# A change to a kernel

A Trainium2 kernel in raw Bass. Each change is traced through the code before it is run; then its result is given, and at the end why.

## The inputs

From the reference program:

~~~python
kernel_name = 'mk_early_fusion_d2_tok_img256_r4_63069a'
~~~

The reference program's inputs, by name, type and shape:

~~~text
x: float32 [8, 64, 64, 64]
txt: float32 [8, 128, 64]
L0_tok_Wq: float32 [64, 64]
L0_tok_bq: float32 [64]
L0_tok_Wk: float32 [64, 64]
L0_tok_bk: float32 [64]
L0_tok_Wv: float32 [64, 64]
L0_tok_bv: float32 [64]
L0_tok_Wo: float32 [64, 64]
L0_tok_bo: float32 [64]
L0_attn_Win: float32 [64, 64]
L0_attn_bin_: float32 [64]
L0_attn_Wout: float32 [64, 64]
L0_attn_bout: float32 [64]
L0_attn_A: float32 [4, 64, 64]
L0_attn_Bm: float32 [4, 64, 64]
L0_attn_Cm: float32 [4, 64, 64]
L0_attn_Dm: float32 [4, 64, 64]
L0_ffn_attention_mask: float32 [8, 1, 1, 1024]
L0_ffn_wr: float32 [64, 1]
L0_ffn_br: float32 [1]
L0_ffn_w1: float32 [64, 256]
L0_ffn_b1: float32 [256]
L0_ffn_w2: float32 [256, 64]
L0_ffn_b2: float32 [64]
L1_attn_Wq: float32 [64, 256]
L1_attn_Wk: float32 [64, 256]
L1_attn_Wv: float32 [64, 256]
L1_attn_Wo: float32 [256, 64]
L1_attn_bo: float32 [64]
L1_ffn_Wr: float32 [64, 64]
L1_ffn_br: float32 [64]
L1_ffn_W1: float32 [64, 64, 128]
L1_ffn_b1: float32 [64, 128]
L1_ffn_W2: float32 [64, 128, 64]
L1_ffn_b2: float32 [64, 64]
~~~

## The kernel

This version passes the check below. Parts that the changes do not touch are left out, as marked.

~~~python
import numpy as np
import concourse.bass as bass
from concourse import mybir
from contextlib import ExitStack
F32 = mybir.dt.float32
BF16 = mybir.dt.bfloat16
I32 = mybir.dt.int32
U32 = mybir.dt.uint32
ALU = mybir.AluOpType
ACT = mybir.ActivationFunctionType
AX = mybir.AxisListType
B, D, IMG = 8, 64, 64
GS, NH = 8, 8
WIN = (IMG // GS) ** 2
KWIN = GS * GS
TXT = 128
T = WIN + TXT
TOK = B * T
PAIRS = B // 2
CHUNKS = WIN // 2
CK = 16
L = T // CK
NPAIR = L // 2
SSM_LAYERS = 4
EPS = 1e-5
HID = 4 * D
CAP = T // 2 - 1
AH, AD = 8, 32
HALF = T // 2
TILES = TOK // HALF
UNIT = 4 * HALF
UNITS = 6 * B
E, EH = 64, 128
EW = EH + D
BLK = 64
NBLK = (2 * TOK + E * (BLK - 1)) // BLK // 8 * 8 + 8
GB = 8
GROUPS = NBLK // GB
SLOTS = NBLK * BLK
WTOK = [("ident", 128), ("tok_WqT", 128), ("tok_Wk", 128), ("tok_WvT", 128), ("tok_WoT", 128),
        ("tok_bq", 1), ("tok_bk", 1), ("tok_bv", 1), ("tok_bo", 1), ("headsel", 16), ("headsel8", 8), ("mean", 1)]
WA = [("A", 64), ("AT", 64), ("BB", 128), ("C", 64)]
WSSM = [("WinT", 128), ("bin", 64), ("WoutT", 128), ("bout", 64)] + [(f"DT{l}", 128) for l in range(SSM_LAYERS)]
WFFN = [("wr", 64), ("br", 1), ("w1", HID), ("b1", 2), ("w2", 128), ("b2", 64), ("sameb", 128), ("isck", CK)]
WEXP = [("Wo", 2 * D), ("bo", D), ("Wr", E), ("rbr", E)]
WMOE = [("b2", D), ("before_e", E), ("upto_e", E), ("iota_m", NBLK), ("steps", TOK // BLK), ("ones", 128)]
WBIT = [("before", 128), ("ones_b", 128), ("iota_e", E)]
def offsets(cols):
    at, out = 0, {}
    for name, n in cols:
        out[name] = (at, n)
        at += n
    return out, at
def build(nc, d, out, stage=9):
    with ExitStack() as ctx:
        def sb(name, shape, dt=F32):
            return ctx.enter_context(nc.sbuf_tensor(name, shape, dt))
        def sem(name):
            return ctx.enter_context(nc.semaphore(name))
        def packed(name, cols, parts=128):
            at, n = offsets(cols)
            t = sb("w_" + name, [parts, n])
            return t, (lambda key: t[:, at[key][0]:at[key][0] + at[key][1]])
        bank = [ctx.enter_context(nc.psum_tensor(f"bank{i}", [128, 512], F32)) for i in range(8)]
        img_tok = nc.dram_tensor("tokens_in", (B, T, D), F32, kind="Internal").ap()
        w_tok, wt = packed("tok", WTOK)
# ... lines 67 to 69 left out
        ident = wt("ident")
        def wa(key, l):
            at, n = offsets(WA)[0][key]
            return w_a[:, l, at:at + n]
        big = sb("big", [128, 3 * IMG * IMG])
        pixels = [big[:, IMG * IMG * u:IMG * IMG * (u + 1)] for u in range(3)]
        xw = [sb(f"windows{u}", [128, WIN, KWIN]) for u in range(2)]
        xT = [sb(f"xT{u}", [128, CHUNKS * 128]) for u in range(2)]
        q_mean = sb("q_mean", [128, PAIRS, WIN])
        heads = sb("heads", [128, 6 * 512])
        q_head = heads[:, 0:1024].rearrange("p (n j) -> p n j", j=16)
        qk_sb = heads[:, 1024:2048]
        qb_sb = sb("qb_sb", [128, 8])
        sT_sb = sb("sT_sb", [128, CHUNKS, 16])
        sc_sb = sb("sc_sb", [128, 8, 64])
# ... lines 85 to 88 left out
        cx_sb = heads[:, 2048:2560].rearrange("p (n h) -> p n h", h=8)
        vm_sb = heads[:, 2560:3072].rearrange("p (n h) -> p n h", h=8)
        ctx_sb = sb("ctx_sb", [128, WIN])
        hT_sb = sb("hT_sb", [128, WIN])
        hn_sb = sb("hn_sb", [64, PAIRS, 128])
        Z = sb("Z", [64, SSM_LAYERS, L, 65])
        pw = sb("pw", [64, 6, SSM_LAYERS, 2, 64])
        R = sb("R", [64, SSM_LAYERS, 4, L])
        KZ = sb("KZ", [128, SSM_LAYERS, 2 * L])
        WS = sb("WS", [128, SSM_LAYERS, NPAIR, 64])
# ... lines 99 to 124 left out
        XS = sb("XS", [64, 4, B, CK])
        x2 = over(0, [128, L, D])
        G = over(0, [128, 2, 2, NPAIR * 128])
# ... lines 128 to 132 left out
        earlier = sb("earlier", [128, L, T], BF16)
# ... lines 134 to 141 left out
        QT = over(3, [128, 2, 2, T])
        KT = over(3, [128, 2, 2, 4, T])
        V = over(4, [HALF, 2, 2, AH, AD + 1])
        S = over(5, [HALF, 3, UNIT])
        S_max = over(1, [HALF, 3, 4])
        PT = over(4, [HALF, 2, UNIT])
# ... lines 148 to 153 left out
        x_slots = nc.dram_tensor("x_slots", (SLOTS, D), F32, kind="Internal").ap()
        y_slots = nc.dram_tensor("y_slots", (SLOTS, D), F32, kind="Internal").ap()
# ... lines 156 to 169 left out
        OH = over(4, [128, 3, L, E], BF16)
# ... lines 171 to 181 left out
        def wb(key):
            at, n = offsets(WBIT)[0][key]
            return w_bit[:, at:at + n]
        def we(key):
            at, n = offsets(WEXP)[0][key]
            return w_exp[:, at:at + n]
        s = {n: sem(n) for n in """wssm_in txt_in consts_set dve_own cbar_ps pow_ps pow_ready z_ps z_ready mt_ps mt_ready r_ps r_ready
            xw_ready q_ready qp_ps qhead_ready qk_ps qk_ready qb_ready xT_ps xT_ready sT_ps sT_ready sc_ps centered
            exped probs pT_ps pT_ready cx_ps cx_ready v_ps ctx_ready o_ps hT_ready hn_ps hn_ready ln_centered
            ln_squared ln_var ln_rstd u_ready uT_ps uTa_ready uTb_ready lin_ps f_ps x_copied xs_ready c_ps y_ready
            gelu_ready hLb_ready wout_ps h_ready ff1_ps ff1_ready ff2_ps wexp_ready wall_ps wall_ready x3_ready xN_ps
# ... lines 193 to 202 left out
        xs = [sem(f"pixels{p}_in") for p in range(PAIRS)]
        LATE = 16 * (6 if stage >= 5 else 4)
        LEVELS = [(2, 1, 1), (4, 2, 2), (8, 4, 4), (12, 8, 4), (24, 12, 12), (48, 24, 24)]
        AT = {m: i for i, (m, _, _) in enumerate(LEVELS)}
        WROW = 2 * L
        def nat(m, l):
            return wa("A", l) if m == 1 else pw[:, AT[m], l, 0, :]
        def tra(m, l):
            return wa("AT", l) if m == 1 else pw[:, AT[m], l, 1, :]
        def flat(t):
            return t[:, :, :].rearrange("p i h -> p (i h)")
        def half_bank(t, k):
            return t[:, 0:8, :] if k == 0 else t[:, 8:L, :]
        def bank_tokens(k, two):
            n = 8 if k == 0 else L - 8
            return bank[two + k][:, 0:64 * n].rearrange("p (i h) -> p i h", h=D)
        def mt_bank(l):
            return 1 + 2 * (l % 3)
        def rows(k):
            return 8 if k == 0 else L - 8
        def unit_shape(n):
            return (4, HALF) if n % 3 == 0 else (2, T)
        def unit_of(n):
            slot = n % 6
            return 4 * (slot // 3) + (0, 0, 2)[slot % 3], int(slot % 3 > 0)
        def tokens_of(k):
            return xN[:, :, :, 4 * k:4 * k + 4].rearrange("p b k i -> p (b k) i")
        block = ctx.enter_context(nc.Block())
        @block.sync
        def _(sp):
            sp.dma_start(w_tok[:, :], d["w_tok"]).then_inc(s["first_in"], 16)
            sp.dma_start(w_a[:, :, :], d["w_a"]).then_inc(s["first_in"], 16)
            for p in range(PAIRS):
                if p >= 3:
                    sp.wait_ge(s["xw_ready"], 8 * (p - 2))
                sp.dma_start(pixels[p % 3][:, :], d["x"][2 * p:2 * p + 2].rearrange("b c w h -> (b c) (w h)"))\
                    .then_inc(xs[p], 16)
            sp.dma_start(img_tok[:, WIN:T, :], d["txt"]).then_inc(s["txt_in"], 16)
            sp.dma_start(w_ssm[:, :], d["w_ssm"]).then_inc(s["wssm_in"], 16)
            sp.dma_start(w_ffn[:, :], d["w_ffn"]).then_inc(s["ffn_in"], 16)
            sp.dma_start(earlier[:, :, :], d["earlier"]).then_inc(s["ffn_in"], 16)
            for p in range(PAIRS):
                sp.wait_ge(s["hn_ready"], p + 1)
                sp.dma_start(img_tok[2 * p:2 * p + 2, 0:WIN, :].rearrange("b n c -> n b c"),
                             hn_sb[:, p, :].rearrange("n (b c) -> n b c", b=2)).then_inc(s["res_out"], 16)
            sp.wait_ge(s["res_out"], 16 * PAIRS)
            sp.wait_ge(s["txt_in"], 16)
            sp.dma_start(flat(hL), img_tok.rearrange("b (k i) h -> (b k) (i h)", i=L)).then_inc(s["res_in"], 16)
            if stage >= 4:
# ... lines 252 to 293 left out
            if stage <= 3:
                sp.wait_ge(s["h2_ready"] if stage == 3 else s["h_ready"] if stage == 2 else s["res_in"], 1 if stage > 1 else 16)
                sp.dma_start(out.rearrange("b (k i) h -> (b k) (i h)", i=L), flat(hL)).then_inc(s["out_done"], 16)
                sp.wait_ge(s["out_done"], 16)
        @block.gpsimd
        def _(pool):
            pool.memset(zero[:, :], 0.0).then_inc(s["zero_set"], 1)
            pool.memset(pT_sb[:, :, :, :], 0.0).then_inc(s["consts_set"], 1)
            pool.memset(KZ[:, :, :], 0.0).then_inc(s["consts_set"], 1)
            pool.memset(XS[:, :, :, :], 0.0).then_inc(s["consts_set"], 1)
            pool.memset(mhalf[:, :], -0.5).then_inc(s["consts_set"], 1)
            for p in range(PAIRS):
                pool.wait_ge(xs[p], 16)
                if p >= 2:
                    pool.wait_ge(s["sT_ps"], p - 1)
                    pool.wait_ge(s["q_ready"], p - 1)
                for gw in range(8):
                    pool.tensor_copy(xw[p % 2][:, 8 * gw:8 * gw + 8, :].rearrange("p gh (r s) -> p gh r s", r=GS),
                                     pixels[p % 3][:, 512 * gw:512 * gw + 512].rearrange("p (r gh s) -> p gh r s", r=GS, gh=8))\
                        .then_inc(s["xw_ready"], 1)
            pool.wait_ge(s["consts_set"], 4)
            if stage < 2:
                return
            def inv_std(n):
                pool.wait_ge(s["ln_var"], n + 1)
                pool.tensor_tensor(rstd[:, :], ln_v[:, :], mhalf[:, 0:L], ALU.pow).then_inc(s["ln_rstd"], 1)
            inv_std(0)
            pool.wait_ge(s["ln_centered"], 1)
            pool.wait_ge(s["wssm_in"], 16)
            pool.tensor_tensor(flat(hL).rearrange("p (i h) -> p i h", h=D), hL[:, :, :],
                               ws("bout").unsqueeze(1).broadcast_to([128, L, D]), ALU.add).then_inc(s["hLb_ready"], 1)
            for n in range(1, 6):
                inv_std(n)
            if stage < 3:
                return
            inv_std(6)
            pool.wait_ge(s["x2_ready"], 1)
            pool.tensor_tensor(hs[:, :, :], hL[:, :, :], x2[:, :, :], ALU.add).then_inc(s["hx_ready"], 1)
            if stage < 4:
                return
            inv_std(7)
            pool.memset(KT[:, :, :, :, :], 0.0).then_inc(s["ones_set"], 1)
            pool.memset(V[:, :, :, :, AD:AD + 1], 1.0).then_inc(s["ones_set"], 1)
            pool.wait_ge(s["res_in"], 32)
            pool.wait_ge(s["late_in"], LATE)
            pool.tensor_tensor(hN[:, :, :], hN[:, :, :], we("bo")[0:HALF, :].unsqueeze(1).broadcast_to([HALF, TILES, D]),
                               ALU.add).then_inc(s["hb_ready"], 1)
            if stage < 5:
                return
            inv_std(8)
            pool.wait_ge(s["h3_ready"], B)
            pool.wait_ge(s["ln_rstd"], 9)
            pool.memset(xT_sb[64:65, :, :], 1.0).then_inc(s["moe_consts"], 1)
            pool.wait_ge(s["slots_zeroed"], 16)
            pool.wait_ge(s["addr_ready"], 1)
            for k in range(2):
                for i in range(L):
                    pool.indirect_dma_start(x_slots, bass.IndirectOffsetOnAxis(addr[:, k, i:i + 1], 0), x4[:, i, :], None)\
                        .then_inc(scattered[(12 * k + i) // 4], 16)
            pool.wait_ge(s["y_stored"], 1)
            for i in range(L):
                for k in range(2):
                    pool.indirect_dma_start(y_back[:, k, i, :], None, y_slots, bass.IndirectOffsetOnAxis(addr[:, k, i:i + 1], 0))\
                        .then_inc(gathered[i // 2], 16)
        @block.scalar
        def _(act):
            copy = nc.scalar.copy
            for n in range(len(LEVELS)):
                act.wait_ge(s["pow_ps"], n + 1)
                copy(pw[:, n, :, :, :].rearrange("p l a n -> p (l a n)"), bank[0][0:64, :]).then_inc(s["pow_ready"], 1)
            def x_blocks(p):
                for g in range(CHUNKS // 4):
                    act.wait_ge(s["xT_ps"], 8 * p + g + 1)
                    if p >= 2:
                        act.wait_ge(s["cx_ps"], p - 1)
                    copy(xT[p % 2][:, 512 * g:512 * g + 512], bank[g % 2][:, :]).then_inc(s["xT_ready"], 1)
            x_blocks(0)
            for p in range(PAIRS):
                act.wait_ge(s["qk_ps"], p + 1)
                if p:
                    act.wait_ge(s["sT_ps"], p)
                copy(qk_sb[:, 0:512], bank[4][:, :])
                copy(qk_sb[:, 512:1024], bank[5][:, :]).then_inc(s["qk_ready"], 1)
                if p + 1 < PAIRS:
                    x_blocks(p + 1)
                act.wait_ge(s["centered"], p + 1)
                nc.scalar.activation(pr_sb[:, :, :], sc_sb[:, :, :], ACT.Exp, scale=float(D // NH) ** -0.5)\
                    .then_inc(s["exped"], 1)
                act.wait_ge(s["cx_ps"], p + 1)
                if p:
                    act.wait_ge(s["v_ps"], p)
                for b in range(2):
                    for k in range(2):
                        last = copy(cx_sb[64 * b:64 * b + 64, 32 * k:32 * k + 32, :],
                                    bank[2 + k][64 * b:64 * b + 64, :].rearrange("p (n b h) -> p n b h", b=2, h=8)[:, :, b, :])
                last.then_inc(s["cx_ready"], 1)
                act.wait_ge(s["hn_ps"], p + 1)
                copy(hn_sb[:, p, :], bank[6][0:64, 256:384]).then_inc(s["hn_ready"], 1)
            if stage < 2:
                return
            def squares(n, src):
                act.wait_ge(s["ln_centered"], n + 1)
                nc.scalar.activation(sq[:, :, :], src, ACT.Square).then_inc(s["ln_squared"], 1)
            def u_blocks(r):
                act.wait_ge(s["uT_ps"], r + 1)
                copy(uT[:, 0:512], bank[0][:, :]).then_inc(s["uTa_ready"], 1)
# ... lines 400 to 428 left out
            def query(b):
                act.wait_ge(s["QKV_ps"], 3 * b + 1)
                nc.scalar.activation(QT[:, b % 2, :, :].rearrange("p m t -> p (m t)"), bank[0][:, 0:2 * T], ACT.Copy,
                                     scale=float(AD) ** -0.5).then_inc(s["Q_ready"], 1)
# ... lines 433 to 485 left out
        def _(dve):
            done = [0]
            def link(ins):
                done[0] += 1
                ins.then_inc(s["dve_own"], 1)
                dve.wait_ge(s["dve_own"], done[0])
# ... lines 492 to 494 left out
            for l in range(SSM_LAYERS):
                copy(Z[:, l, 0, 0:64], ident[0:64, 0:64])
            dve.wait_ge(s["cbar_ps"], 1)
            copy(Z[:, :, 0, 64], bank[7][0:64, 0:SSM_LAYERS]).then_inc(s["z_ready"], 1)
            for n, m in enumerate((1, 2, 4, 8)):
                k = min(m, L - m)
                dve.wait_ge(s["z_ps"], n + 1)
                for l in range(SSM_LAYERS):
                    ins = copy(Z[:, l, m:m + k, :], bank[1 + l][0:64, 0:65 * k].rearrange("p (j n) -> p j n", n=65))
                ins.then_inc(s["z_ready"], 1)
            dve.wait_ge(s["z_ready"], 5)
            copy(R[:, :, 0, :], Z[:, :, :, 64]).then_inc(s["r_ready"], 1)
            def mt_copies(l):
                dve.wait_ge(s["mt_ps"], l + 1)
                k = mt_bank(l)
                for half in range(2):
                    q = slice(64 * half, 64 * half + 64)
                    odd = 1 - half
                    copy(WS[q, l, 0:4, :], bank[k][q, :].rearrange("p (j a n) -> p j a n", a=2, n=64)[:, :, odd, :])
                    copy(WS[q, l, 4:6, :], bank[k + 1][q, 0:256].rearrange("p (j a n) -> p j a n", a=2, n=64)[:, :, odd, :])
                    ins = copy(KZ[q, l, L + half:2 * L - 1 + half], bank[k + 1][q, 256:256 + L - 1])
                ins.then_inc(s["mt_ready"], 1)
            dve.wait_ge(s["consts_set"], 4)
            for l in range(SSM_LAYERS):
                mt_copies(l)
            for k in range(1, 4):
                dve.wait_ge(s["r_ps"], k)
                copy(R[:, :, k, :], bank[7][0:64, 0:SSM_LAYERS * L].rearrange("p (l j) -> p l j", j=L)).then_inc(s["r_ready"], 1)
            def means(p):
                for gw in range(8):
                    dve.wait_ge(s["xw_ready"], 8 * p + gw + 1)
                    ins = red(q_mean[:, p, :].rearrange("p (g w c) -> p g c w", g=4, w=2)[:, gw // 2, 4 * (gw % 2):4 * (gw % 2) + 4, :],
                              xw[p % 2][:, 8 * gw:8 * gw + 8, :].rearrange("p (c w) k -> p c w k", w=2), AX.X, ALU.add)
                link(ins)
                ts(q_mean[:, p, :], q_mean[:, p, :], 1.0 / KWIN, None, ALU.mult).then_inc(s["q_ready"], 1)
            means(0)
            for p in range(PAIRS):
                dve.wait_ge(s["qp_ps"], p + 1)
                nc.vector.scalar_tensor_tensor(
                    q_head[:, :, :], bank[6][:, 0:WIN].unsqueeze(2).broadcast_to([128, WIN, 16]), wt("tok_bq"),
                    wt("headsel").unsqueeze(1).broadcast_to([128, WIN, 16]), ALU.add, ALU.mult).then_inc(s["qhead_ready"], 1)
                dve.wait_ge(s["qk_ps"], p + 1)
                copy(qb_sb[:, :], bank[6][:, 64:72]).then_inc(s["qb_ready"], 1)
                dve.wait_ge(s["sT_ps"], p + 1)
                for w in range(2):
                    for k in range(2):
                        ins = copy(sT_sb[64 * w:64 * w + 64, 16 * k:16 * k + 16, :],
                                   bank[2 + k][64 * w:64 * w + 64, :].rearrange("p (c w j) -> p c w j", w=2, j=16)[:, :, w, :])
                ins.then_inc(s["sT_ready"], 1)
                dve.wait_ge(s["sc_ps"], p + 1)
                dve.wait_ge(s["qb_ready"], p + 1)
                link(tt(sc_sb[:, :, :], bank[5][:, :].rearrange("p (g k) -> p g k", k=64),
                        qb_sb[:, :].unsqueeze(2).broadcast_to([128, 8, 64]), ALU.add))
                link(red(mx_sb[:, :], sc_sb[:, :, :], AX.X, ALU.max))
                tt(sc_sb[:, :, :], sc_sb[:, :, :], mx_sb[:, :].unsqueeze(2).broadcast_to([128, 8, 64]), ALU.subtract)\
                    .then_inc(s["centered"], 1)
                dve.wait_ge(s["exped"], p + 1)
                link(red(sm_sb[:, :], pr_sb[:, :, :], AX.X, ALU.add))
                link(nc.vector.reciprocal(sm_sb[:, :], sm_sb[:, :]))
                tt(pr_sb[:, :, :], pr_sb[:, :, :], sm_sb[:, :].unsqueeze(2).broadcast_to([128, 8, 64]), ALU.mult)\
                    .then_inc(s["probs"], 1)
                dve.wait_ge(s["pT_ps"], p + 1)
                if p:
                    dve.wait_ge(s["cx_ps"], p)
                for w in range(2):
                    ins = copy(pT_sb[64 * w:64 * w + 64, :, w, :],
                               bank[7][64 * w:64 * w + 64, :].rearrange("p (c j) -> p c j", j=16))
                ins.then_inc(s["pT_ready"], 1)
                if p + 1 < PAIRS:
                    means(p + 1)
                dve.wait_ge(s["v_ps"], p + 1)
                link(tt(vm_sb[:, :, :], bank[4][:, :].rearrange("p (n h) -> p n h", h=8),
                        wt("headsel8").unsqueeze(1).broadcast_to([128, WIN, 8]), ALU.mult))
                link(red(ctx_sb[:, :], vm_sb[:, :, :], AX.X, ALU.add))
                ts(ctx_sb[:, :], ctx_sb[:, :], wt("tok_bv"), None, ALU.add).then_inc(s["ctx_ready"], 1)
                dve.wait_ge(s["o_ps"], p + 1)
                link(ts(ctx_sb[:, :], bank[6][:, 128:192], wt("tok_bo"), None, ALU.add))
                order = "p (g c w) -> p g c w"
                tt(hT_sb[:, :].rearrange(order, g=4, w=2), ctx_sb[:, :].rearrange(order, g=4, w=2),
                   q_mean[:, p, :].rearrange("p (g w c) -> p g c w", g=4, w=2), ALU.add).then_inc(s["hT_ready"], 1)
            if stage < 2:
                return
            def norm(n, src, dst, then):
                link(red(ln_s[:, :], src, AX.X, ALU.add))
                link(ts(ln_m[:, :], ln_s[:, :], 1.0 / D, None, ALU.mult))
                tt(xc[:, :, :], src, ln_m[:, :].unsqueeze(2).broadcast_to([128, L, D]), ALU.subtract)\
                    .then_inc(s["ln_centered"], 1)
                dve.wait_ge(s["ln_squared"], n + 1)
                link(red(ln_q[:, :], sq[:, :, :], AX.X, ALU.add))
                ts(ln_v[:, :], ln_q[:, :], 1.0 / D, EPS, ALU.mult, ALU.add).then_inc(s["ln_var"], 1)
                dve.wait_ge(s["ln_rstd"], n + 1)
                dve.wait_ge(s["ln_centered"], n + 1)
                tt(dst, xc[:, :, :], rstd[:, :].unsqueeze(2).broadcast_to([128, L, D]), ALU.mult).then_inc(s[then], 1)
            def u_blocks(r):
                dve.wait_ge(s["uT_ps"], r + 1)
                copy(uT[:, 512:768], bank[1][:, 0:256]).then_inc(s["uTb_ready"], 1)
# ... lines 591 to 664 left out
            def value(b):
                dve.wait_ge(s["QKV_ps"], 3 * b + 3)
                copy(V[:, b % 2, :, :, 0:AD], bank[0][0:HALF, :].rearrange("p (a h d) -> p a h d", a=2, h=AH))\
                    .then_inc(s["V_ready"], 1)
# ... lines 669 to 792 left out
        def _(pe):
            def mm(out, lhsT, rhs, start=True, stop=True, **kw):
                return nc.tensor.matmul(out, lhsT, rhs, start=start, stop=stop, **kw)
            def transpose(out, in_, n):
                return nc.tensor.transpose(out, in_, ident[0:n, 0:n])
# ... lines 798 to 801 left out
            def level(n):
                m, a, b = LEVELS[n]
                if n:
                    pe.wait_ge(s["pow_ready"], n)
                for l in range(SSM_LAYERS):
                    mm(bank[0][0:64, 128 * l:128 * l + 64], tra(a, l), nat(b, l))
                    ins = mm(bank[0][0:64, 128 * l + 64:128 * l + 128], nat(b, l), tra(a, l))
                ins.then_inc(s["pow_ps"], 1)
            def extend(n):
                m = 1 << n
                k = min(m, L - m)
                pe.wait_ge(s["z_ready"], n + 1)
                for l in range(SSM_LAYERS):
                    ins = mm(bank[1 + l][0:64, 0:65 * k], nat(m, l), Z[:, l, 0:k, :])
                ins.then_inc(s["z_ps"], 1)
            for n in range(4):
                level(n)
                extend(n)
            level(4)
            pe.wait_ge(s["z_ready"], 5)
            for l in range(SSM_LAYERS):
                if l == 3:
                    pe.wait_ge(s["mt_ready"], 1)
                k = mt_bank(l)
                mm(bank[k][:, :], wa("BB", l), Z[:, l, 0:8, 0:64])
                mm(bank[k + 1][:, 0:256], wa("BB", l), Z[:, l, 8:12, 0:64])
                mm(bank[k + 1][:, 256:256 + L - 1], wa("BB", l), Z[:, l, 0:L - 1, 64]).then_inc(s["mt_ps"], 1)
            level(5)
            pe.wait_ge(s["pow_ready"], 6)
            for k in range(1, 4):
                pe.wait_ge(s["r_ready"], k)
                for l in range(SSM_LAYERS):
                    ins = mm(bank[7][0:64, L * l:L * l + L], nat(48, l), R[:, l, k - 1, :])
                ins.then_inc(s["r_ps"], 1)
            def chunk(p, c):
                return xw[p % 2][:, 2 * c:2 * c + 2, :].rearrange("p n k -> p (n k)")
            def x_blocks(p):
                for g in range(CHUNKS // 4):
                    pe.wait_ge(s["xw_ready"], 8 * p + g + 1)
                    n = 8 * p + g
                    if n >= 2:
                        pe.wait_ge(s["xT_ready"], n - 1)
                    for k in range(4):
                        ins = transpose(bank[g % 2][:, 128 * k:128 * k + 128], chunk(p, 4 * g + k), 128)
                    ins.then_inc(s["xT_ps"], 1)
            x_blocks(0)
            for p in range(PAIRS):
                pe.wait_ge(s["q_ready"], p + 1)
                if p:
                    pe.wait_ge(s["hn_ready"], p)
                    pe.wait_ge(s["hT_ready"], p)
                mm(bank[6][:, 0:WIN], wt("tok_WqT"), q_mean[:, p, :]).then_inc(s["qp_ps"], 1)
                pe.wait_ge(s["qhead_ready"], p + 1)
                if p:
                    pe.wait_ge(s["centered"], p)
                    pe.wait_ge(s["ctx_ready"], p)
                qh = q_head[:, :, :].rearrange("p n j -> p (n j)")
                mm(bank[4][:, :], wt("tok_Wk"), qh[:, 0:512])
                mm(bank[5][:, :], wt("tok_Wk"), qh[:, 512:1024])
                for g in range(4):
                    for w in range(2):
                        ins = mm(bank[6][:, 64 + 2 * g + w:65 + 2 * g + w], qh[:, 128 * (2 * g + w):128 * (2 * g + w) + 128],
                                 wt("tok_bk"))
                ins.then_inc(s["qk_ps"], 1)
                pe.wait_ge(s["qk_ready"], p + 1)
                if p:
                    pe.wait_ge(s["cx_ready"], p)
                for c in range(CHUNKS):
                    ins = mm(bank[2 + c // 16][:, 32 * (c % 16):32 * (c % 16) + 32], chunk(p, c),
                             qk_sb[:, :].rearrange("p (g w c j) -> p g c w j", g=4, w=2, c=8)[:, c // 8, c % 8])
                ins.then_inc(s["sT_ps"], 1)
                pe.wait_ge(s["sT_ready"], p + 1)
                for g in range(4):
                    ins = transpose(bank[5][:, 128 * g:128 * g + 128],
                                    sT_sb[:, 8 * g:8 * g + 8, :].rearrange("p c j -> p (c j)"), 128)
                ins.then_inc(s["sc_ps"], 1)
                if p + 1 < PAIRS:
                    x_blocks(p + 1)
                pe.wait_ge(s["probs"], p + 1)
                for g in range(4):
                    ins = transpose(bank[7][:, 128 * g:128 * g + 128],
                                    pr_sb[:, 2 * g:2 * g + 2, :].rearrange("p w k -> p (w k)"), 128)
                ins.then_inc(s["pT_ps"], 1)
                pe.wait_ge(s["pT_ready"], p + 1)
                pe.wait_ge(s["xT_ready"], 8 * (p + 1))
                for c in range(CHUNKS):
                    ins = mm(bank[2 + c // 16][:, 32 * (c % 16):32 * (c % 16) + 32],
                             xT[p % 2][:, 128 * c:128 * c + 128], pT_sb[:, c, :, :].rearrange("p w j -> p (w j)"))
                ins.then_inc(s["cx_ps"], 1)
                pe.wait_ge(s["cx_ready"], p + 1)
                mm(bank[4][:, :], wt("tok_WvT"), cx_sb[:, :, :].rearrange("p n h -> p (n h)")).then_inc(s["v_ps"], 1)
                pe.wait_ge(s["ctx_ready"], p + 1)
                mm(bank[6][:, 128:192], wt("tok_WoT"), ctx_sb[:, :]).then_inc(s["o_ps"], 1)
                pe.wait_ge(s["hT_ready"], p + 1)
                transpose(bank[6][0:64, 256:384], hT_sb[:, :], 128).then_inc(s["hn_ps"], 1)
            if stage < 2:
                return
            def u_blocks(r, src):
                for j in range(NPAIR):
                    ins = transpose(bank[j // 4][:, 128 * (j % 4):128 * (j % 4) + 128],
                                    src[:, 2 * j:2 * j + 2, :].rearrange("p i h -> p (i h)"), 128)
                ins.then_inc(s["uT_ps"], 1)
            def u(j):
                return uT[:, 128 * j:128 * j + 128]
            def project(w):
                for j in range(NPAIR):
                    ins = mm(bank[2 + j // 4][:, 128 * (j % 4):128 * (j % 4) + 128], u(j), w)
                return ins
# ... lines 910 to 912 left out
            pe.wait_ge(s["uTb_ready"], 1)
            pe.wait_ge(s["wssm_in"], 16)
            project(ws("WinT")).then_inc(s["lin_ps"], 1)
            pe.wait_ge(s["u_ready"], 2)
            u_blocks(1, hs)
            pe.wait_ge(s["mt_ready"], 4)
            pe.wait_ge(s["r_ready"], 4)
            for l in range(SSM_LAYERS):
                pe.wait_ge(s["uTa_ready"], l + 2)
                pe.wait_ge(s["uTb_ready"], l + 2)
# ... lines 923 to 984 left out
            def tokens(b):
                return xN[:, b, :, :].rearrange("p k i -> p (k i)")
# ... lines 987 to 1062 left out
            def blocks64(src, then):
                for i in range(L):
                    ins = transpose(bank[i // 4][0:64, 128 * (i % 4):128 * (i % 4) + 128], src[:, i, :], 128)
                ins.then_inc(s[then], 1)
# ... lines 1067 to 1118 left out
DEBUG_STAGE = 9
# ... lines 1120 to 1127 left out
def _diag2(m):
    out = np.zeros((128, 128), np.float32)
    out[:64, :64] = m
    out[64:, 64:] = m
    return out
def _twice(v):
    return np.concatenate([v, v], axis=0)
def _row(v, parts=128):
    return np.broadcast_to(np.reshape(v, (1, -1)), (parts, v.size))
# ... lines 1137 to 1184 left out
def kernel(**inputs):
# ... lines 1186 to 1191 left out
    for name, v in feeds.items():
        v = np.ascontiguousarray(v)
        arrays[f"in_{name}"] = v
        args[name] = nc.dram_tensor(f"in_{name}", v.shape, mybir.dt.from_np(v.dtype), kind="ExternalInput").ap()
    out = nc.dram_tensor("out_0", (B, T, D), F32, kind="ExternalOutput").ap()
# ... lines 1197 to 1200 left out
~~~

## The check

Each version is built for the chip and then run in the instruction-level simulator with its race detector on. The run must end, and the outputs must be finite and agree with the reference within bounds. A version can fail by a data race, a semaphore race, a deadlock, NaN or inf, wrong values, a read of memory that it has not written, or a refusal by the build. The simulator fills memory that was never written with NaN and refuses most reads of bytes that still belong to an earlier tile.

## Change 1, to the kernel above

~~~diff
--- before.py
+++ after.py
@@ -17,6 +17,7 @@
 T = WIN + TXT
 TOK = B * T
 PAIRS = B // 2
+POOL_ROWS = 5
 CHUNKS = WIN // 2
 CK = 16
 L = T // CK
@@ -75,6 +76,7 @@
         pixels = [big[:, IMG * IMG * u:IMG * IMG * (u + 1)] for u in range(3)]
         xw = [sb(f"windows{u}", [128, WIN, KWIN]) for u in range(2)]
         xT = [sb(f"xT{u}", [128, CHUNKS * 128]) for u in range(2)]
+        q_sum = sb("q_sum", [128, WIN])
         q_mean = sb("q_mean", [128, PAIRS, WIN])
         heads = sb("heads", [128, 6 * 512])
         q_head = heads[:, 0:1024].rearrange("p (n j) -> p n j", j=16)
@@ -185,8 +187,8 @@
         def we(key):
             at, n = offsets(WEXP)[0][key]
             return w_exp[:, at:at + n]
-        s = {n: sem(n) for n in """wssm_in txt_in consts_set dve_own cbar_ps pow_ps pow_ready z_ps z_ready mt_ps mt_ready r_ps r_ready
-            xw_ready q_ready qp_ps qhead_ready qk_ps qk_ready qb_ready xT_ps xT_ready sT_ps sT_ready sc_ps centered
+        s = {n: sem(n) for n in """wssm_in txt_in consts_set dve_own cbar_ps pow_ps pow_ready z_ps z_ready mt_ps mt_ready r_ready
+            xw_pool_ready xw_act_ready q_ready qp_ps qhead_ready qk_ps qk_ready qb_ready xT_ps xT_ready sT_ps sT_ready sc_ps centered
             exped probs pT_ps pT_ready cx_ps cx_ready v_ps ctx_ready o_ps hT_ready hn_ps hn_ready ln_centered
             ln_squared ln_var ln_rstd u_ready uT_ps uTa_ready uTb_ready lin_ps f_ps x_copied xs_ready c_ps y_ready
             gelu_ready hLb_ready wout_ps h_ready ff1_ps ff1_ready ff2_ps wexp_ready wall_ps wall_ready x3_ready xN_ps
@@ -216,8 +218,9 @@
         def bank_tokens(k, two):
             n = 8 if k == 0 else L - 8
             return bank[two + k][:, 0:64 * n].rearrange("p (i h) -> p i h", h=D)
-        def mt_bank(l):
-            return 1 + 2 * (l % 3)
+        def sort_row(copy, p, gw):
+            return copy(xw[p % 2][:, 8 * gw:8 * gw + 8, :].rearrange("p gh (r s) -> p gh r s", r=GS),
+                        pixels[p % 3][:, 512 * gw:512 * gw + 512].rearrange("p (r gh s) -> p gh r s", r=GS, gh=8))
         def rows(k):
             return 8 if k == 0 else L - 8
         def unit_shape(n):
@@ -234,7 +237,9 @@
             sp.dma_start(w_a[:, :, :], d["w_a"]).then_inc(s["first_in"], 16)
             for p in range(PAIRS):
                 if p >= 3:
-                    sp.wait_ge(s["xw_ready"], 8 * (p - 2))
+                    sp.wait_ge(s["xw_pool_ready"], POOL_ROWS * (p - 2))
+                    sp.wait_ge(s["xw_act_ready"], (8 - POOL_ROWS) * (p - 2))
+                    sp.wait_ge(s["q_ready"], p - 2)
                 sp.dma_start(pixels[p % 3][:, :], d["x"][2 * p:2 * p + 2].rearrange("b c w h -> (b c) (w h)"))\
                     .then_inc(xs[p], 16)
             sp.dma_start(img_tok[:, WIN:T, :], d["txt"]).then_inc(s["txt_in"], 16)
@@ -306,11 +311,9 @@
                 pool.wait_ge(xs[p], 16)
                 if p >= 2:
                     pool.wait_ge(s["sT_ps"], p - 1)
-                    pool.wait_ge(s["q_ready"], p - 1)
-                for gw in range(8):
-                    pool.tensor_copy(xw[p % 2][:, 8 * gw:8 * gw + 8, :].rearrange("p gh (r s) -> p gh r s", r=GS),
-                                     pixels[p % 3][:, 512 * gw:512 * gw + 512].rearrange("p (r gh s) -> p gh r s", r=GS, gh=8))\
-                        .then_inc(s["xw_ready"], 1)
+                    pool.wait_ge(s["xT_ps"], 8 * (p - 1))
+                for gw in range(POOL_ROWS):
+                    sort_row(pool.tensor_copy, p, gw).then_inc(s["xw_pool_ready"], 1)
             pool.wait_ge(s["consts_set"], 4)
             if stage < 2:
                 return
@@ -358,37 +361,67 @@
         @block.scalar
         def _(act):
             copy = nc.scalar.copy
-            for n in range(len(LEVELS)):
+            def powers(n):
                 act.wait_ge(s["pow_ps"], n + 1)
                 copy(pw[:, n, :, :, :].rearrange("p l a n -> p (l a n)"), bank[0][0:64, :]).then_inc(s["pow_ready"], 1)
-            def x_blocks(p):
-                for g in range(CHUNKS // 4):
+            def sort(p):
+                act.wait_ge(xs[p], 16)
+                if p >= 2:
+                    act.wait_ge(s["sT_ps"], p - 1)
+                    act.wait_ge(s["xT_ps"], 8 * (p - 1))
+                for gw in range(POOL_ROWS, 8):
+                    sort_row(copy, p, gw).then_inc(s["xw_act_ready"], 1)
+            def x_blocks(p, blocks):
+                if p >= 2:
+                    act.wait_ge(s["cx_ps"], p - 1)
+                for g in blocks:
                     act.wait_ge(s["xT_ps"], 8 * p + g + 1)
-                    if p >= 2:
-                        act.wait_ge(s["cx_ps"], p - 1)
                     copy(xT[p % 2][:, 512 * g:512 * g + 512], bank[g % 2][:, :]).then_inc(s["xT_ready"], 1)
-            x_blocks(0)
-            for p in range(PAIRS):
+            def keyed_queries(p):
                 act.wait_ge(s["qk_ps"], p + 1)
                 if p:
                     act.wait_ge(s["sT_ps"], p)
                 copy(qk_sb[:, 0:512], bank[4][:, :])
                 copy(qk_sb[:, 512:1024], bank[5][:, :]).then_inc(s["qk_ready"], 1)
-                if p + 1 < PAIRS:
-                    x_blocks(p + 1)
+            def exponentials(p):
                 act.wait_ge(s["centered"], p + 1)
                 nc.scalar.activation(pr_sb[:, :, :], sc_sb[:, :, :], ACT.Exp, scale=float(D // NH) ** -0.5)\
                     .then_inc(s["exped"], 1)
+            def weighted_pixels(p):
                 act.wait_ge(s["cx_ps"], p + 1)
                 if p:
                     act.wait_ge(s["v_ps"], p)
                 for b in range(2):
                     for k in range(2):
                         last = copy(cx_sb[64 * b:64 * b + 64, 32 * k:32 * k + 32, :],
-                                    bank[2 + k][64 * b:64 * b + 64, :].rearrange("p (n b h) -> p n b h", b=2, h=8)[:, :, b, :])
+                                    bank[4 + k][64 * b:64 * b + 64, :].rearrange("p (n b h) -> p n b h", b=2, h=8)[:, :, b, :])
                 last.then_inc(s["cx_ready"], 1)
+            def tokens_out(p):
                 act.wait_ge(s["hn_ps"], p + 1)
-                copy(hn_sb[:, p, :], bank[6][0:64, 256:384]).then_inc(s["hn_ready"], 1)
+                copy(hn_sb[:, p, :], bank[7][0:64, 256:384]).then_inc(s["hn_ready"], 1)
+            for n in range(4):
+                powers(n)
+            sort(0)
+            powers(4)
+            powers(5)
+            x_blocks(0, range(4))
+            keyed_queries(0)
+            sort(1)
+            x_blocks(0, range(4, 8))
+            exponentials(0)
+            for p in range(PAIRS):
+                if p + 1 < PAIRS:
+                    x_blocks(p + 1, range(4))
+                    keyed_queries(p + 1)
+                if p + 2 < PAIRS:
+                    sort(p + 2)
+                weighted_pixels(p)
+                if p:
+                    tokens_out(p - 1)
+                if p + 1 < PAIRS:
+                    x_blocks(p + 1, range(4, 8))
+                    exponentials(p + 1)
+            tokens_out(PAIRS - 1)
             if stage < 2:
                 return
             def squares(n, src):
@@ -504,55 +537,58 @@
                 ins.then_inc(s["z_ready"], 1)
             dve.wait_ge(s["z_ready"], 5)
             copy(R[:, :, 0, :], Z[:, :, :, 64]).then_inc(s["r_ready"], 1)
-            def mt_copies(l):
+            dve.wait_ge(s["consts_set"], 4)
+            def scan_matrices(l):
                 dve.wait_ge(s["mt_ps"], l + 1)
-                k = mt_bank(l)
                 for half in range(2):
                     q = slice(64 * half, 64 * half + 64)
                     odd = 1 - half
-                    copy(WS[q, l, 0:4, :], bank[k][q, :].rearrange("p (j a n) -> p j a n", a=2, n=64)[:, :, odd, :])
-                    copy(WS[q, l, 4:6, :], bank[k + 1][q, 0:256].rearrange("p (j a n) -> p j a n", a=2, n=64)[:, :, odd, :])
-                    ins = copy(KZ[q, l, L + half:2 * L - 1 + half], bank[k + 1][q, 256:256 + L - 1])
-                ins.then_inc(s["mt_ready"], 1)
-            dve.wait_ge(s["consts_set"], 4)
-            for l in range(SSM_LAYERS):
-                mt_copies(l)
-            for k in range(1, 4):
-                dve.wait_ge(s["r_ps"], k)
-                copy(R[:, :, k, :], bank[7][0:64, 0:SSM_LAYERS * L].rearrange("p (l j) -> p l j", j=L)).then_inc(s["r_ready"], 1)
-            def means(p):
-                for gw in range(8):
-                    dve.wait_ge(s["xw_ready"], 8 * p + gw + 1)
-                    ins = red(q_mean[:, p, :].rearrange("p (g w c) -> p g c w", g=4, w=2)[:, gw // 2, 4 * (gw % 2):4 * (gw % 2) + 4, :],
-                              xw[p % 2][:, 8 * gw:8 * gw + 8, :].rearrange("p (c w) k -> p c w k", w=2), AX.X, ALU.add)
+                    copy(WS[q, l, 0:4, :], bank[0][q, :].rearrange("p (j a n) -> p j a n", a=2, n=64)[:, :, odd, :])
+                    copy(WS[q, l, 4:6, :], bank[1][q, 0:256].rearrange("p (j a n) -> p j a n", a=2, n=64)[:, :, odd, :])
+                    ins = copy(KZ[q, l, L + half:2 * L - 1 + half], bank[1][q, 256:256 + L - 1])
+                if l:
+                    ins = copy(R[:, :, l, :], bank[1][0:64, 320:320 + SSM_LAYERS * L].rearrange("p (m j) -> p m j", j=L))
+                    ins.then_inc(s["r_ready"], 1)
+                else:
+                    ins.then_inc(s["mt_ready"], 1)
+            def means(p, rows):
+                dve.wait_ge(xs[p], 16)
+                for gw in rows:
+                    ins = red(q_sum[:, 8 * gw:8 * gw + 8],
+                              pixels[p % 3][:, 512 * gw:512 * gw + 512].rearrange("p (r gh s) -> p gh r s", r=GS, gh=8), AX.XY, ALU.add)
                 link(ins)
-                ts(q_mean[:, p, :], q_mean[:, p, :], 1.0 / KWIN, None, ALU.mult).then_inc(s["q_ready"], 1)
-            means(0)
-            for p in range(PAIRS):
+                if gw == 7:
+                    ts(q_mean[:, p, :].rearrange("p (g w c) -> p g c w", g=4, w=2), q_sum[:, :].rearrange("p (g c w) -> p g c w", g=4, w=2),
+                       1.0 / KWIN, None, ALU.mult).then_inc(s["q_ready"], 1)
+            def head_queries(p):
                 dve.wait_ge(s["qp_ps"], p + 1)
                 nc.vector.scalar_tensor_tensor(
                     q_head[:, :, :], bank[6][:, 0:WIN].unsqueeze(2).broadcast_to([128, WIN, 16]), wt("tok_bq"),
                     wt("headsel").unsqueeze(1).broadcast_to([128, WIN, 16]), ALU.add, ALU.mult).then_inc(s["qhead_ready"], 1)
                 dve.wait_ge(s["qk_ps"], p + 1)
                 copy(qb_sb[:, :], bank[6][:, 64:72]).then_inc(s["qb_ready"], 1)
+            def own_scores(p):
                 dve.wait_ge(s["sT_ps"], p + 1)
                 for w in range(2):
                     for k in range(2):
                         ins = copy(sT_sb[64 * w:64 * w + 64, 16 * k:16 * k + 16, :],
                                    bank[2 + k][64 * w:64 * w + 64, :].rearrange("p (c w j) -> p c w j", w=2, j=16)[:, :, w, :])
                 ins.then_inc(s["sT_ready"], 1)
+            def center(p):
                 dve.wait_ge(s["sc_ps"], p + 1)
                 dve.wait_ge(s["qb_ready"], p + 1)
-                link(tt(sc_sb[:, :, :], bank[5][:, :].rearrange("p (g k) -> p g k", k=64),
+                link(tt(sc_sb[:, :, :], bank[2][:, :].rearrange("p (g k) -> p g k", k=64),
                         qb_sb[:, :].unsqueeze(2).broadcast_to([128, 8, 64]), ALU.add))
                 link(red(mx_sb[:, :], sc_sb[:, :, :], AX.X, ALU.max))
                 tt(sc_sb[:, :, :], sc_sb[:, :, :], mx_sb[:, :].unsqueeze(2).broadcast_to([128, 8, 64]), ALU.subtract)\
                     .then_inc(s["centered"], 1)
+            def normalise(p):
                 dve.wait_ge(s["exped"], p + 1)
                 link(red(sm_sb[:, :], pr_sb[:, :, :], AX.X, ALU.add))
                 link(nc.vector.reciprocal(sm_sb[:, :], sm_sb[:, :]))
                 tt(pr_sb[:, :, :], pr_sb[:, :, :], sm_sb[:, :].unsqueeze(2).broadcast_to([128, 8, 64]), ALU.mult)\
                     .then_inc(s["probs"], 1)
+            def spread_probabilities(p):
                 dve.wait_ge(s["pT_ps"], p + 1)
                 if p:
                     dve.wait_ge(s["cx_ps"], p)
@@ -560,18 +596,45 @@
                     ins = copy(pT_sb[64 * w:64 * w + 64, :, w, :],
                                bank[7][64 * w:64 * w + 64, :].rearrange("p (c j) -> p c j", j=16))
                 ins.then_inc(s["pT_ready"], 1)
-                if p + 1 < PAIRS:
-                    means(p + 1)
+            def values(p):
                 dve.wait_ge(s["v_ps"], p + 1)
-                link(tt(vm_sb[:, :, :], bank[4][:, :].rearrange("p (n h) -> p n h", h=8),
+                link(tt(vm_sb[:, :, :], bank[3][:, :].rearrange("p (n h) -> p n h", h=8),
                         wt("headsel8").unsqueeze(1).broadcast_to([128, WIN, 8]), ALU.mult))
                 link(red(ctx_sb[:, :], vm_sb[:, :, :], AX.X, ALU.add))
                 ts(ctx_sb[:, :], ctx_sb[:, :], wt("tok_bv"), None, ALU.add).then_inc(s["ctx_ready"], 1)
+            def add_queries(p):
                 dve.wait_ge(s["o_ps"], p + 1)
-                link(ts(ctx_sb[:, :], bank[6][:, 128:192], wt("tok_bo"), None, ALU.add))
                 order = "p (g c w) -> p g c w"
-                tt(hT_sb[:, :].rearrange(order, g=4, w=2), ctx_sb[:, :].rearrange(order, g=4, w=2),
+                link(ts(hT_sb[:, :], bank[7][:, 128:192], wt("tok_bo"), None, ALU.add))
+                tt(hT_sb[:, :].rearrange(order, g=4, w=2), hT_sb[:, :].rearrange(order, g=4, w=2),
                    q_mean[:, p, :].rearrange("p (g w c) -> p g c w", g=4, w=2), ALU.add).then_inc(s["hT_ready"], 1)
+            means(0, range(8))
+            head_queries(0)
+            means(1, range(4))
+            own_scores(0)
+            center(0)
+            means(1, range(4, 8))
+            normalise(0)
+            scan_matrices(0)
+            for p in range(PAIRS):
+                if p + 1 < PAIRS:
+                    head_queries(p + 1)
+                spread_probabilities(p)
+                if p + 1 < PAIRS:
+                    own_scores(p + 1)
+                if p:
+                    add_queries(p - 1)
+                if p + 1 < PAIRS:
+                    center(p + 1)
+                    if p + 2 < PAIRS:
+                        means(p + 2, range(4))
+                    normalise(p + 1)
+                values(p)
+                if p + 1 < PAIRS:
+                    if p + 2 < PAIRS:
+                        means(p + 2, range(4, 8))
+                    scan_matrices(p + 1)
+            add_queries(PAIRS - 1)
             if stage < 2:
                 return
             def norm(n, src, dst, then):
@@ -818,43 +881,43 @@
                 level(n)
                 extend(n)
             level(4)
-            pe.wait_ge(s["z_ready"], 5)
-            for l in range(SSM_LAYERS):
-                if l == 3:
-                    pe.wait_ge(s["mt_ready"], 1)
-                k = mt_bank(l)
-                mm(bank[k][:, :], wa("BB", l), Z[:, l, 0:8, 0:64])
-                mm(bank[k + 1][:, 0:256], wa("BB", l), Z[:, l, 8:12, 0:64])
-                mm(bank[k + 1][:, 256:256 + L - 1], wa("BB", l), Z[:, l, 0:L - 1, 64]).then_inc(s["mt_ps"], 1)
             level(5)
-            pe.wait_ge(s["pow_ready"], 6)
-            for k in range(1, 4):
-                pe.wait_ge(s["r_ready"], k)
-                for l in range(SSM_LAYERS):
-                    ins = mm(bank[7][0:64, L * l:L * l + L], nat(48, l), R[:, l, k - 1, :])
-                ins.then_inc(s["r_ps"], 1)
+            def scan_matrices(l):
+                pe.wait_ge(s["xT_ready"], 8 * (l + 1))
+                mm(bank[0][:, :], wa("BB", l), Z[:, l, 0:8, 0:64])
+                mm(bank[1][:, 0:256], wa("BB", l), Z[:, l, 8:12, 0:64])
+                ins = mm(bank[1][:, 256:256 + L - 1], wa("BB", l), Z[:, l, 0:L - 1, 64])
+                if l:
+                    pe.wait_ge(s["r_ready"], l)
+                    for m in range(SSM_LAYERS):
+                        ins = mm(bank[1][0:64, 320 + L * m:320 + L * m + L], nat(48, m), R[:, m, l - 1, :])
+                ins.then_inc(s["mt_ps"], 1)
             def chunk(p, c):
                 return xw[p % 2][:, 2 * c:2 * c + 2, :].rearrange("p n k -> p (n k)")
-            def x_blocks(p):
-                for g in range(CHUNKS // 4):
-                    pe.wait_ge(s["xw_ready"], 8 * p + g + 1)
+            def x_blocks(p, blocks):
+                for g in blocks:
+                    if g < POOL_ROWS:
+                        pe.wait_ge(s["xw_pool_ready"], POOL_ROWS * p + g + 1)
+                    else:
+                        pe.wait_ge(s["xw_act_ready"], (8 - POOL_ROWS) * p + g - POOL_ROWS + 1)
                     n = 8 * p + g
                     if n >= 2:
                         pe.wait_ge(s["xT_ready"], n - 1)
+                    if p and g == 0:
+                        pe.wait_ge(s["r_ready"], p)
+                        pe.wait_ge(s["mt_ready"], 1)
                     for k in range(4):
                         ins = transpose(bank[g % 2][:, 128 * k:128 * k + 128], chunk(p, 4 * g + k), 128)
                     ins.then_inc(s["xT_ps"], 1)
-            x_blocks(0)
-            for p in range(PAIRS):
+            def project_queries(p):
                 pe.wait_ge(s["q_ready"], p + 1)
                 if p:
-                    pe.wait_ge(s["hn_ready"], p)
-                    pe.wait_ge(s["hT_ready"], p)
+                    pe.wait_ge(s["qb_ready"], p)
                 mm(bank[6][:, 0:WIN], wt("tok_WqT"), q_mean[:, p, :]).then_inc(s["qp_ps"], 1)
+            def keyed_queries(p):
                 pe.wait_ge(s["qhead_ready"], p + 1)
-                if p:
-                    pe.wait_ge(s["centered"], p)
-                    pe.wait_ge(s["ctx_ready"], p)
+                if p >= 2:
+                    pe.wait_ge(s["cx_ready"], p - 1)
                 qh = q_head[:, :, :].rearrange("p n j -> p (n j)")
                 mm(bank[4][:, :], wt("tok_Wk"), qh[:, 0:512])
                 mm(bank[5][:, :], wt("tok_Wk"), qh[:, 512:1024])
@@ -863,37 +926,81 @@
                         ins = mm(bank[6][:, 64 + 2 * g + w:65 + 2 * g + w], qh[:, 128 * (2 * g + w):128 * (2 * g + w) + 128],
                                  wt("tok_bk"))
                 ins.then_inc(s["qk_ps"], 1)
+            def scores(p):
+                pe.wait_ge(s["xw_pool_ready"], POOL_ROWS * (p + 1))
+                pe.wait_ge(s["xw_act_ready"], (8 - POOL_ROWS) * (p + 1))
                 pe.wait_ge(s["qk_ready"], p + 1)
                 if p:
-                    pe.wait_ge(s["cx_ready"], p)
+                    pe.wait_ge(s["centered"], p)
+                if p >= 2:
+                    pe.wait_ge(s["ctx_ready"], p - 1)
                 for c in range(CHUNKS):
                     ins = mm(bank[2 + c // 16][:, 32 * (c % 16):32 * (c % 16) + 32], chunk(p, c),
                              qk_sb[:, :].rearrange("p (g w c j) -> p g c w j", g=4, w=2, c=8)[:, c // 8, c % 8])
                 ins.then_inc(s["sT_ps"], 1)
+            def turn_scores(p):
                 pe.wait_ge(s["sT_ready"], p + 1)
                 for g in range(4):
-                    ins = transpose(bank[5][:, 128 * g:128 * g + 128],
+                    ins = transpose(bank[2][:, 128 * g:128 * g + 128],
                                     sT_sb[:, 8 * g:8 * g + 8, :].rearrange("p c j -> p (c j)"), 128)
                 ins.then_inc(s["sc_ps"], 1)
-                if p + 1 < PAIRS:
-                    x_blocks(p + 1)
+            def turn_probabilities(p):
                 pe.wait_ge(s["probs"], p + 1)
+                if p >= 2:
+                    pe.wait_ge(s["hn_ready"], p - 1)
                 for g in range(4):
                     ins = transpose(bank[7][:, 128 * g:128 * g + 128],
                                     pr_sb[:, 2 * g:2 * g + 2, :].rearrange("p w k -> p (w k)"), 128)
                 ins.then_inc(s["pT_ps"], 1)
+            def weighted_pixels(p):
                 pe.wait_ge(s["pT_ready"], p + 1)
                 pe.wait_ge(s["xT_ready"], 8 * (p + 1))
                 for c in range(CHUNKS):
-                    ins = mm(bank[2 + c // 16][:, 32 * (c % 16):32 * (c % 16) + 32],
+                    ins = mm(bank[4 + c // 16][:, 32 * (c % 16):32 * (c % 16) + 32],
                              xT[p % 2][:, 128 * c:128 * c + 128], pT_sb[:, c, :, :].rearrange("p w j -> p (w j)"))
                 ins.then_inc(s["cx_ps"], 1)
+            def project_values(p):
                 pe.wait_ge(s["cx_ready"], p + 1)
-                mm(bank[4][:, :], wt("tok_WvT"), cx_sb[:, :, :].rearrange("p n h -> p (n h)")).then_inc(s["v_ps"], 1)
+                mm(bank[3][:, :], wt("tok_WvT"), cx_sb[:, :, :].rearrange("p n h -> p (n h)")).then_inc(s["v_ps"], 1)
+            def project_out(p):
+                if p:
+                    pe.wait_ge(s["hn_ready"], p)
+                pe.wait_ge(s["pT_ready"], min(p + 2, PAIRS))
                 pe.wait_ge(s["ctx_ready"], p + 1)
-                mm(bank[6][:, 128:192], wt("tok_WoT"), ctx_sb[:, :]).then_inc(s["o_ps"], 1)
+                mm(bank[7][:, 128:192], wt("tok_WoT"), ctx_sb[:, :]).then_inc(s["o_ps"], 1)
+            def turn_tokens(p):
                 pe.wait_ge(s["hT_ready"], p + 1)
-                transpose(bank[6][0:64, 256:384], hT_sb[:, :], 128).then_inc(s["hn_ps"], 1)
+                transpose(bank[7][0:64, 256:384], hT_sb[:, :], 128).then_inc(s["hn_ps"], 1)
+            pe.wait_ge(s["pow_ready"], 6)
+            pe.wait_ge(s["z_ready"], 5)
+            x_blocks(0, range(4))
+            project_queries(0)
+            keyed_queries(0)
+            x_blocks(0, range(4, 8))
+            scores(0)
+            turn_scores(0)
+            scan_matrices(0)
+            for p in range(PAIRS):
+                if p + 1 < PAIRS:
+                    project_queries(p + 1)
+                    x_blocks(p + 1, range(4))
+                    keyed_queries(p + 1)
+                turn_probabilities(p)
+                if p + 1 < PAIRS:
+                    scores(p + 1)
+                if p:
+                    project_out(p - 1)
+                weighted_pixels(p)
+                if p:
+                    turn_tokens(p - 1)
+                if p + 1 < PAIRS:
+                    turn_scores(p + 1)
+                    x_blocks(p + 1, range(4, 8))
+                project_values(p)
+                if p + 1 < PAIRS:
+                    scan_matrices(p + 1)
+            project_out(PAIRS - 1)
+            turn_tokens(PAIRS - 1)
             if stage < 2:
                 return
             def u_blocks(r, src):
@@ -915,8 +1022,7 @@
             project(ws("WinT")).then_inc(s["lin_ps"], 1)
             pe.wait_ge(s["u_ready"], 2)
             u_blocks(1, hs)
-            pe.wait_ge(s["mt_ready"], 4)
-            pe.wait_ge(s["r_ready"], 4)
+            pe.wait_ge(s["r_ready"], SSM_LAYERS)
             for l in range(SSM_LAYERS):
                 pe.wait_ge(s["uTa_ready"], l + 2)
                 pe.wait_ge(s["uTb_ready"], l + 2)
~~~

### Trace

1. Hunks in order.
   - Constants: `POOL_ROWS = 5`, and a new SBUF tensor `q_sum` [128, 64] F32.
   - Semaphores: `r_ps` and `xw_ready` go; `xw_pool_ready` and `xw_act_ready` come.
   - `mt_bank` goes; `sort_row` comes.
   - SP: three waits before the load of `pixels[0]` for p=3.
   - Pool: rows 0..4 only, with a new `xT_ps` wait.
   - ACT: split into `sort`, `x_blocks`, `keyed_queries` and others, pipelined one pair ahead; cx is read from banks 4/5, hn from bank 7.
   - DVE: means come from `pixels`; scan matrices move to banks 0/1 and are interleaved; scores go to bank 2, values to bank 3, output to bank 7.
   - PE: matching split, and R powers in bank 1 columns 320:368.
   - Tail: `r_ready` 4 replaces `mt_ready` 4 plus `r_ready` 4.

2. Window index map. A row writes `q_sum[:, 8 * gw:8 * gw + 8]`, so position 16g+2c+w holds the sum. The `ts` reads `(g c w)` and writes `(g w c)`. The old code put gw=3, gh=5 at g=1, c=4+2=6, w=1. The new source position is 29 = 16+12+1, the same g, c, w. `AX.XY` reduces r and s of `p gh r s`, giving [128, 8], which fits the output. The operands are fp32 SBUF with three free dims. `link(ins)` orders the sums before the `ts`. Values close.

3. Can `pixels[0]` be overwritten early, now that three engines read it? At p=3, SP waits pool 5, act 3, `q_ready` 1. `q_ready` 1 comes from the `ts` after all eight reductions of pair 0, so every reader has finished. Pool, ACT and DVE each wait `xs[p]` before reading. Closed.

4. `xw[0]` rewritten at p=2, by Pool (rows 0..4) and ACT (rows 5..7). Readers are now only PE: `scores(0)` and `x_blocks(0)`. Both writers wait `sT_ps` 1 and `xT_ps` 8. Dropping the `q_ready` wait is safe because DVE no longer reads `xw`. PE reads row g: g=4 waits pool 5p+5; g=5 waits act 3p+1; g=7 waits act 3p+3. `scores(p)` runs before `x_blocks(p, range(4, 8))` for p>=1, and it waits both full counts itself, 5(p+1) and 3(p+1). Closed.

5. Banks 0/1. Before `x_blocks(0, ...)`, PE waits `pow_ready` 6 and `z_ready` 5, so the power and Z copies are out. `scan_matrices(l)` waits `xT_ready` 8(l+1), so every ACT copy of that pair is done. `x_blocks(1)` at g=0 waits `r_ready` 1 and `mt_ready` 1, the latter from DVE's scan 0. `x_blocks(2)` waits `r_ready` 2, from scan 1; `x_blocks(3)` waits 3. Columns in bank 1 are 0:256, 256:267 and 320:368 (L=12), disjoint. Nothing accumulates across matmuls, so by the Trainium skill's PSUM page a later `first_mm` clears bits but not data. Closed.

6. R chain. DVE sets `r_ready` 1 from Z. PE scan 1 waits `r_ready` 1 and reads R[..., 0, :]; DVE copies R[..., 1, :] and makes it 2; scan 3 makes it 4. `nat(48)` is `pw` slot 5, covered by `pow_ready` 6. The final wait of 4 follows every WS and KZ copy on DVE's queue, the Trainium skill calling that queue strict FIFO, with the increment on completion. The KZ memset is covered by `consts_set` 4.

7. Banks 2/3. `scores(p)` waits `centered` p (bank 2 read out) and, for p>=2, `ctx_ready` p-1 (bank 3). `turn_scores` waits `sT_ready`. `project_values(1)` follows `turn_scores(2)`, which waited `sT_ready` 3, so bank 3 has been read. Does the last trip have cover? `project_values(3)` has no `scores(4)` before it, but `project_out(2)` in that trip waits `ctx_ready` 3. Closed.

8. Banks 4/5. `weighted_pixels(0)` overwrites what `keyed_queries(1)` left; `scores(1)` before it waits `qk_ready` 2. `keyed_queries(2)` waits `cx_ready` 1 and `keyed_queries(3)` waits 2. `weighted_pixels(3)` follows `project_values(2)`, which waited `cx_ready` 3. Bank 6 holds only columns 0:72; `project_queries(p)` waits `qb_ready` p, DVE's last read of it.

9. Bank 7. `turn_probabilities(1)` follows `weighted_pixels(0)`, which waited `pT_ready` 1. From p=2 it waits `hn_ready` p-1. `project_out(q)` waits `pT_ready` min(q+2, 4): for q=0, 2, so `spread_probabilities(1)` is done; for q=3, 4, the last. It also waits `hn_ready` q. `turn_tokens` waits `hT_ready`, after DVE read columns 128:192. One writer or reader at a time.

10. SBUF reuse.
    - `ctx_sb`: `values(1)` follows `add_queries(0)`, which waited `o_ps` 1.
    - `hT_sb`: `add_queries(1)` waits `o_ps` 2, issued after `turn_tokens(0)`.
    - `pr_sb`: `exponentials(1)` waits `centered` 2, which needs `sc_ps` 2, after `turn_probabilities(0)` on PE.
    - `sc_sb`: `center(1)` follows `normalise(0)`, which waited `exped` 1.
    - `q_head`: `head_queries` ends on `qk_ps`.
    - `q_sum`: its next writes follow `qp_ps` waits or DVE links.
    - `pT_sb` keeps its `cx_ps` wait, `cx_sb` its `v_ps`, `qk_sb` its `sT_ps`, `xT` its `cx_ps` p-1.

11. Is there a cycle? Startup: ACT does powers 0..3, sort 0, powers 4 and 5; PE's level 5 needs `pow_ready` 5, then 6. ACT's `keyed_queries(0)` needs `qk_ps` 1, issued before PE's blocks 4..7. `sort(1)` needs only `xs[1]`. Trip p=1: PE `project_queries(2)` needs `q_ready` 3, from DVE after `values(0)`, whose `v_ps` 1 is in trip 0. DVE `head_queries(2)` follows scan 1, whose `mt_ps` 2 ends PE's trip 0. PE `turn_probabilities(1)`, `scores(2)`, `project_out(0)` need `probs` 2, `qk_ready` 3, `pT_ready` 2, `ctx_ready` 1; each producer stands earlier on its queue. `turn_tokens(0)` needs `hT_ready` 1: DVE `add_queries(0)` follows `own_scores(2)`, fed by `scores(2)`. ACT `exponentials(2)` needs `tokens_out(0)` and blocks 4..7, both fed before PE `project_values(1)`; DVE `normalise(2)` then frees `values(1)`. Trip 3 only drops stages. No cycle.

12. Semaphores: each new counter has one incrementing engine, and the waits are monotone. Legality: the ACT copy takes SBUF to SBUF with three free dims; Pool touches no PSUM. `q_sum` costs 256 bytes per partition. The bodies of `over` and the first `u_blocks` wait are left out and are not guessed.

13. Forecast: no fault found. The riskiest new access is PE's reuse of banks 0/1 between transposes and scan matrices, closed by `pe.wait_ge(s["xT_ready"], 8 * (l + 1))` one way and `pe.wait_ge(s["r_ready"], p)` with `mt_ready` 1 the other. The version should pass.

Verdict before the run: it passes the check (chance of passing: 87 in 100).

### Result

The version passed the check.

## Why change 1 passed

A near version failed with a data race:

~~~text
PsumBankConflict: PSUM bank conflict (core 0): PE WRITE(bank7) and the earlier Activation READ(bank7) both use PSUM bank 7, partitions 0-31, and nothing orders them: the earlier instruction is Activation instruction #81 and engine PE is only synchronized with Activation instructions through #80.
Prior Instruction I-518 : ACT TensorCopy wait:S[hn_ps]>=3 out=[dt.float32@hn_sb_set+256:[[512, 64], [1, 128]]] in=[dt.float32@bank7_set+256:[[512, 64], [1, 128]]]  update:S[hn_ready]++1
[cut]
~~~

From that version to this one:

~~~diff
--- before.py
+++ after.py
@@ -964,4 +964,6 @@
                 mm(bank[3][:, :], wt("tok_WvT"), cx_sb[:, :, :].rearrange("p n h -> p (n h)")).then_inc(s["v_ps"], 1)
             def project_out(p):
+                if p:
+                    pe.wait_ge(s["hn_ready"], p)
                 pe.wait_ge(s["pT_ready"], min(p + 2, PAIRS))
                 pe.wait_ge(s["ctx_ready"], p + 1)
~~~

The easiest place to break is bank 7, which ACT's `tokens_out` reads and PE's next `project_out` writes. The earlier kernel kept this output in bank 6, where PE waited `hn_ready` p before its next `project_queries`. That wait is now gone from there.

For `project_out(1)` and `project_out(2)`, the wait in `turn_probabilities(2)` and `turn_probabilities(3)`, for `hn_ready` 1 and 2, already covers the previous token read. After the loop no `turn_probabilities(4)` exists. `project_out(3)` follows `turn_tokens(2)`, and its `pT_ready` 4 and `ctx_ready` 4 do not cover ACT's `tokens_out(2)`. ACT issues `weighted_pixels(3)` before `tokens_out(2)`, so even `cx_ready` 4 stops one instruction short.

The near version lacked `pe.wait_ge(s["hn_ready"], p)` under `if p:` in `project_out`. Its message names the ACT read I-518, waiting `hn_ps` 3 and incrementing `hn_ready`, and says PE is synchronized only through #80 while that read is #81. The PE instruction is not printed; it is likely the matmul of `project_out(3)`. In the passing version that call waits `hn_ready` 3. The rule is in the message and in the Trainium skill's PSUM page: two engines on one bank and quadrant must be ordered, even at different columns.

The trace in hindsight. The forecast was right. Step 9 decided it: for q=3 it lists `pT_ready` 4 and adds "It also waits `hn_ready` q", the wait the near version lacked. It does not say that this wait alone orders `project_out(3)` after `tokens_out(2)`. Step 13 put the greatest risk at banks 0/1, whereas the run that failed did so at bank 7. Step 12's "the waits are monotone" holds only in that no counter is reset: on PE `scores(1)` waits `xw_act_ready` 6 and the later `x_blocks(1, range(4, 8))` waits 4, 5 and 6, which is harmless. Step 12 left `over` and the first `u_blocks` wait open; the pass settles these in the simulator only, and nothing for the chip.

To carry over. When a software-pipelined kernel moves a PSUM result to another bank, check the epilogue calls after the loop for each cross-engine wait that inside the loop comes from a neighbouring stage, and count which ACT instruction the remaining semaphores really reach.
